# Hand-synchronised pre-norm block: linear attention, top-2 routing into 128-row slots, and a pipelined expert feed-forward

A Trainium2 kernel in raw Bass, reviewed for correctness before it was run.

## The reference

~~~python
import numpy as np
import jax
import jax.numpy as jnp
def _softmax(x, axis=-1):
    return jax.nn.softmax(x, axis=axis)
def _gelu(x):
    return jax.nn.gelu(x, approximate=True)
def _silu(x):
    return jax.nn.silu(x)
def _sigmoid(x):
    return jax.nn.sigmoid(x)
def _layernorm(x, axis=-1, eps=1e-05):
    m = jnp.mean(x, axis=axis, keepdims=True)
    v = jnp.var(x, axis=axis, keepdims=True)
    return (x - m) / jnp.sqrt(v + eps)
def _scatter_add(tgt, idx, src, axis=0):
    return tgt.at[idx].add(src)
def _segment_sum(src, seg, n):
    return jax.ops.segment_sum(src, seg, n)
kernel_name = 'mk_seq_preln_d1_jaxref_r4_b33e4a'
def setup_inputs(seed: int=0):
    np.random.seed(seed)
    _w = jnp.asarray
    def _L0_attn_setup():
        import jax, jax.numpy as jnp
        import numpy as np
        EMB = 512
        HEADS = 16
        HEAD_DIM = EMB // HEADS
        SCALE = float(np.sqrt(HEAD_DIM))
        SRMS_SCALE = 1.0 / float(np.sqrt(HEAD_DIM))
        def _srms_norm(x, scale):
            xf = x.astype(jnp.float32)
            norm = jnp.linalg.norm(xf * scale, axis=-1, keepdims=True)
            norm = jnp.maximum(norm, 1e-12)
            return (xf / norm).astype(x.dtype)
        key = jax.random.key(seed)
        ks = jax.random.split(key, 6)
        B, L = (4, 1024)
        std = 1.0 / np.sqrt(EMB)
        return {'x': jax.random.normal(ks[0], (B, L, EMB), dtype=jnp.float32), 'wq': jax.random.normal(ks[1], (EMB, EMB), dtype=jnp.float32) * std, 'wk': jax.random.normal(ks[2], (EMB, EMB), dtype=jnp.float32) * std, 'wv': jax.random.normal(ks[3], (EMB, EMB), dtype=jnp.float32) * std, 'wu': jax.random.normal(ks[4], (EMB, EMB), dtype=jnp.float32) * std, 'wo': jax.random.normal(ks[5], (EMB, EMB), dtype=jnp.float32) * std}
    _L0_attn_in = _L0_attn_setup()
    def _L0_ffn_setup():
        import jax, jax.numpy as jnp
        import numpy as np
        TOP_K = 2
        def moe_forward(x, w_gate_router, w_gate_proj, w_up_proj, w_down_proj):
            E = w_gate_router.shape[0]
            scores = jnp.einsum('bsd,ed->bse', x, w_gate_router)
            topk_scores, topk_idx = jax.lax.top_k(scores, TOP_K)
            topk_probs = jax.nn.softmax(topk_scores, axis=-1)
            weights = jnp.sum(topk_probs[..., None] * jax.nn.one_hot(topk_idx, E, dtype=x.dtype), axis=-2)
            gate = jnp.einsum('bsd,efd->bsef', x, w_gate_proj)
            up = jnp.einsum('bsd,efd->bsef', x, w_up_proj)
            hidden = jax.nn.silu(gate) * up
            out = jnp.einsum('bsef,edf,bse->bsd', hidden, w_down_proj, weights)
            return out
        key = jax.random.key(seed)
        k1, k2, k3, k4, k5 = jax.random.split(key, 5)
        B, S, D, E, F = (2, 256, 512, 8, 192)
        scale_in = 1.0 / np.sqrt(D)
        scale_ff = 1.0 / np.sqrt(F)
        return {'x': jax.random.normal(k1, (B, S, D), dtype=jnp.float32), 'w_gate_router': jax.random.normal(k2, (E, D), dtype=jnp.float32) * scale_in, 'w_gate_proj': jax.random.normal(k3, (E, F, D), dtype=jnp.float32) * scale_in, 'w_up_proj': jax.random.normal(k4, (E, F, D), dtype=jnp.float32) * scale_in, 'w_down_proj': jax.random.normal(k5, (E, D, F), dtype=jnp.float32) * scale_ff}
    _L0_ffn_in = _L0_ffn_setup()
    _d = {'L0_attn_x': _L0_attn_in['x'], 'L0_attn_wq': _L0_attn_in['wq'], 'L0_attn_wk': _L0_attn_in['wk'], 'L0_attn_wv': _L0_attn_in['wv'], 'L0_attn_wu': _L0_attn_in['wu'], 'L0_attn_wo': _L0_attn_in['wo'], 'L0_ffn_w_gate_router': _L0_ffn_in['w_gate_router'], 'L0_ffn_w_gate_proj': _L0_ffn_in['w_gate_proj'], 'L0_ffn_w_up_proj': _L0_ffn_in['w_up_proj'], 'L0_ffn_w_down_proj': _L0_ffn_in['w_down_proj']}
    _x0 = _d['L0_attn_x']
    _d['L0_attn_x'] = jax.random.normal(jax.random.fold_in(jax.random.key(seed), 1), (2, 1024, 512), dtype=_x0.dtype)
    del _x0
    return _d
def reference(L0_attn_x, L0_attn_wq, L0_attn_wk, L0_attn_wv, L0_attn_wu, L0_attn_wo, L0_ffn_w_gate_router, L0_ffn_w_gate_proj, L0_ffn_w_up_proj, L0_ffn_w_down_proj):
    def _L0_attn_ref(x, wq, wk, wv, wu, wo):
        import jax, jax.numpy as jnp
        import numpy as np
        EMB = 512
        HEADS = 16
        HEAD_DIM = EMB // HEADS
        SCALE = float(np.sqrt(HEAD_DIM))
        SRMS_SCALE = 1.0 / float(np.sqrt(HEAD_DIM))
        def _srms_norm(x, scale):
            xf = x.astype(jnp.float32)
            norm = jnp.linalg.norm(xf * scale, axis=-1, keepdims=True)
            norm = jnp.maximum(norm, 1e-12)
            return (xf / norm).astype(x.dtype)
        B, L, D = x.shape
        H, hd = (HEADS, HEAD_DIM)
        def proj(w):
            t = jnp.einsum('bld,ed->ble', x, w)
            return t.reshape(B, L, H, hd).transpose(0, 2, 1, 3)
        Q = jax.nn.relu(proj(wq)) / SCALE
        K = jax.nn.relu(proj(wk)) / SCALE
        V = proj(wv)
        U = jax.nn.silu(proj(wu))
        KV = jnp.einsum('bhld,bhle->bhde', K, V)
        O = jnp.einsum('bhld,bhde->bhle', Q, KV)
        O = _srms_norm(O, SRMS_SCALE) * U
        O = O.transpose(0, 2, 1, 3).reshape(B, L, D)
        return jnp.einsum('bld,ed->ble', O, wo)
    def _L0_ffn_ref(x, w_gate_router, w_gate_proj, w_up_proj, w_down_proj):
        import jax, jax.numpy as jnp
        import numpy as np
        TOP_K = 2
        def moe_forward(x, w_gate_router, w_gate_proj, w_up_proj, w_down_proj):
            E = w_gate_router.shape[0]
            scores = jnp.einsum('bsd,ed->bse', x, w_gate_router)
            topk_scores, topk_idx = jax.lax.top_k(scores, TOP_K)
            topk_probs = jax.nn.softmax(topk_scores, axis=-1)
            weights = jnp.sum(topk_probs[..., None] * jax.nn.one_hot(topk_idx, E, dtype=x.dtype), axis=-2)
            gate = jnp.einsum('bsd,efd->bsef', x, w_gate_proj)
            up = jnp.einsum('bsd,efd->bsef', x, w_up_proj)
            hidden = jax.nn.silu(gate) * up
            out = jnp.einsum('bsef,edf,bse->bsd', hidden, w_down_proj, weights)
            return out
        return moe_forward(x, w_gate_router, w_gate_proj, w_up_proj, w_down_proj)
    x = L0_attn_x
    x = x + _L0_attn_ref(_layernorm(x, axis=-1), L0_attn_wq, L0_attn_wk, L0_attn_wv, L0_attn_wu, L0_attn_wo)
    x = x + _L0_ffn_ref(_layernorm(x, axis=-1), L0_ffn_w_gate_router, L0_ffn_w_gate_proj, L0_ffn_w_up_proj, L0_ffn_w_down_proj)
    return x
_drawn_inputs = setup_inputs
def setup_inputs(seed=0):
    import zlib
    import numpy as np
    out = dict(_drawn_inputs(seed))
    spreads = {}
    factors = {}
    for name, (base, spread) in spreads.items():
        noise = np.random.default_rng([zlib.crc32(name.encode()), seed]).standard_normal(out[name].shape)
        drawn = base * np.exp(spread * noise) if base else spread * noise
        out[name] = jnp.asarray(drawn.astype(out[name].dtype))
    for name, factor in factors.items():
        out[name] = (out[name] * factor).astype(out[name].dtype)
    return out
~~~

## The kernel

A first version; none has passed the check yet.

The kernel runs LayerNorm, 16-head linear attention with RMS-normalised and gated output, then a top-2 mixture of experts, all in raw Bass with explicit semaphores. Attention streams each batch through rotating PSUM banks. Routing ranks tokens with triangular and all-ones matmuls, assigns each (token, choice) pair a slot in an expert-sorted list of 39 tiles, and inverts that map with a one-hot matmul. Each 128-slot tile then runs one dynamically indexed expert, and the two results per token are gathered and combined with the residual.

~~~python
from contextlib import ExitStack
import concourse.bass as bass
from concourse import mybir
ALU = mybir.AluOpType
ACT = mybir.ActivationFunctionType
F32 = mybir.dt.float32
BF16 = mybir.dt.bfloat16
I32 = mybir.dt.int32
U32 = mybir.dt.uint32
AX_X = mybir.AxisListType.X
P = 128
D = 512
C = D // P
HD = 32
H = D // HD
G = P // HD
E = 8
F = 192
FP = 96
FH = F // FP
EPS = 1e-5
def attention_and_moe(nc, x, wqkvu, wo, wrouter, wgateup, wdown, h_dram, y_dram, out):
    T = x.shape[0]
    B = 2
    L = T // B
    NT = T // P
    TB = L // P
    BLK = 4
    NB = TB // BLK
    NPAIR = 2 * T
    NS = (NPAIR + E * (P - 1)) // P
    R2 = 2 * NT
    with ExitStack() as ctx:
        def sb(name, shape, dt=F32):
            return ctx.enter_context(nc.sbuf_tensor(name, shape, dt))
        def sem(name):
            return ctx.enter_context(nc.semaphore(name))
        w_attn = sb("w_attn", [P, 4, C, D])
        w_o = sb("w_o", [P, C, D])
        w_r = sb("w_r", [P, C, E])
        w_gu = sb("w_gu", [P, E, C * 2 * F])
        w_dn = w_attn[0:FP, :, :, :].rearrange("p a c n -> p (a c n)").rearrange("p (e n) -> p e n", e=E)
        rows = sb("rows", [P, NT, D])
        ident = sb("ident", [P, P])
        expo = sb("expo", [P, H])
        arena_size = 2 * C * BLK * P + C * L + TB * D + 4 * D + C * P + 2 * D + 4 * D + 4 * C * P
        arena = sb("arena", [P, arena_size])
        used = [0]
        def carve(n):
            used[0] += n
            assert used[0] <= arena_size, (used[0], arena_size)
            return arena[:, used[0] - n:used[0]]
        xT = carve(NB * C * BLK * P).rearrange("p (b c n) -> p b c n", b=NB, c=C)
        qT = carve(C * L).rearrange("p (c n) -> p c n", c=C)
        u = carve(TB * D).rearrange("p (t n) -> p t n", t=TB)
        k_sb = carve(2 * D).rearrange("p (b n) -> p b n", b=2)
        v_sb = carve(2 * D).rearrange("p (b n) -> p b n", b=2)
        kv_bd = carve(C * P).rearrange("p (c n) -> p c n", c=C)
        xn = carve(2 * D).rearrange("p (b n) -> p b n", b=2)
        sq = k_sb
        att = carve(2 * D).rearrange("p (b n) -> p b n", b=2)
        h_sb = carve(2 * D).rearrange("p (b n) -> p b n", b=2)
        attT = carve(2 * C * P).rearrange("p (b c n) -> p b c n", b=2, c=C)
        hT = carve(2 * C * P).rearrange("p (b c n) -> p b c n", b=2, c=C)
        used[0] = 0
        xg = carve(2 * D).rearrange("p (b n) -> p b n", b=2)
        xgT = carve(2 * C * P).rearrange("p (b c n) -> p b c n", b=2, c=C)
        sg = carve(2 * F).rearrange("p (b n) -> p b n", b=2)
        hid = carve(2 * F).rearrange("p (b n) -> p b n", b=2)
        hidT = carve(2 * FH * P).rearrange("p (b c n) -> p b c n", b=2, c=FH)
        y_sb = carve(2 * D).rearrange("p (b n) -> p b n", b=2)
        ya = carve(4 * D).rearrange("p (b n) -> p b n", b=4)
        yb = carve(4 * D).rearrange("p (b n) -> p b n", b=4)
        hot = [carve(NT * E).rearrange("p (t e) -> p t e", t=NT) for _ in range(2)]
        slot_all = carve(NT * E).rearrange("p (t e) -> p t e", t=NT)
        picked = carve(NT * E).rearrange("p (t e) -> p t e", t=NT)
        above = carve(E * NT).rearrange("p (e k) -> p e k", e=E)
        before = carve(NS * E).rearrange("p (s e) -> p s e", s=NS)
        iota_hi = carve(R2 * NS).rearrange("p (r s) -> p r s", r=R2)
        iota_lo = carve(P)
        hit_lo = carve(R2 * P // 2).bitcast(BF16).rearrange("p (r n) -> p r n", r=R2)
        hit_hi = carve(R2 * NS).rearrange("p (r s) -> p r s", r=R2)
        id_hi = carve(R2 * NS).bitcast(BF16).rearrange("p (r a s) -> p r a s", r=R2, a=2)
        bstat = sb("bstat", [P, BLK, 6])
        mv = sb("mv", [P, BLK, 2])
        rstd = sb("rstd", [P, 2, BLK])
        ss = sb("ss", [P, 2, H])
        rn = sb("rn", [P, 2, H])
        rn_in = sb("rn_in", [P, H])
        scores = sb("scores", [P, NT, E])
        top = sb("top", [P, NT, E])
        top_id = sb("top_id", [P, NT, E], U32)
        top_idf = sb("top_idf", [P, 2, NT])
        mask = sb("mask", [P, NT, E], BF16)
        iota_e = sb("iota_e", [P, E])
        thresh = sb("thresh", [P, NT])
        upto = sb("upto", [P, E, E])
        js = sb("js", [P, NS])
        nums = sb("nums", [P, 4, E])
        slotf = sb("slotf", [P, 2, NT])
        slot = sb("slot", [P, 2, NT], I32)
        lo_i = sb("lo_i", [P, 2, NT], I32)
        hi_i = sb("hi_i", [P, 2, NT], I32)
        lo_f = sb("lo_f", [P, 2 * NT])
        hi_f = sb("hi_f", [P, 2 * NT])
        part = sb("part", [P, 1])
        tile_no = sb("tile_no", [P, NT])
        tri = sb("tri", [P, P], BF16)
        ones = sb("ones", [P, P], BF16)
        token_f = sb("token_f", [P, 2, NS])
        token = sb("token", [P, NS], U32)
        expert_f = sb("expert_f", [P, NS])
        expert = sb("expert", [P, NS], I32)
        pick = sb("pick", [P, 2], U32)
        gap = sb("gap", [P, NT])
        egap = sb("egap", [P, NT])
        prob = sb("prob", [P, 2, NT])
        ps = [ctx.enter_context(nc.psum_tensor(f"ps{i}", [P, 512], F32)) for i in range(8)]
        tp = ps[0:2]
        pj = ps[2:5]
        kv_ps = ps[5]
        o_ps = ps[6:8]
        s_x = [sem(f"x_loaded{i}") for i in range(NB)]
        s_w = [sem(f"w_loaded_{n}") for n in "qkvuo"]
        s_wr = sem("router_loaded")
        s_wgu = sem("gateup_loaded")
        s_wdn = sem("down_loaded")
        s_const = sem("constants_made")
        s_bst = sem("stats_made")
        s_var = sem("var_made")
        s_rsi = sem("rstd_base_made")
        s_rstd = sem("rstd_made")
        s_xn = sem("xn_made")
        s_h = sem("h_made")
        s_hsaved = [sem(f"h_saved{i}") for i in range(2)]
        s_tp = sem("transposed")
        s_tpst = sem("transposed_stored")
        s_kvf = sem("k_or_v_filled")
        s_kvs = sem("k_or_v_stored")
        s_uf, s_us = sem("u_filled"), sem("u_stored")
        s_qf, s_qs = sem("q_filled"), sem("q_stored")
        s_kvused = sem("kv_used")
        s_sts = sem("state_stored")
        s_of = sem("o_filled")
        s_sq = sem("squares_made")
        s_ss = sem("square_sums_made")
        s_rni = sem("norm_base_made")
        s_rn = sem("norm_made")
        s_a1 = sem("normed")
        s_att = sem("gated")
        s_pf, s_x1 = sem("attn_out_filled"), sem("x1_made")
        s_rf, s_sc = sem("scores_filled"), sem("scores_stored")
        s_v = sem("routing_step_vector")
        s_cnt = sem("ranks_filled")
        s_eg = sem("exp_made")
        s_tok = sem("tokens_filled")
        s_route = sem("routing_made")
        s_pick = sem("pick_made")
        s_xg = [sem(f"gathered{i}") for i in range(2)]
        s_xgt, s_xgs = sem("slots_transposed"), sem("slots_stored")
        s_guf, s_sg, s_hid = sem("gateup_filled"), sem("silu_made"), sem("hidden_made")
        s_ht, s_hts = sem("hidden_transposed"), sem("hidden_stored")
        s_yf, s_ys = sem("y_filled"), sem("y_stored")
        s_ysv = [sem(f"y_saved{i}") for i in range(2)]
        s_cpick = sem("combine_pick_made")
        s_ya = [sem(f"y_gathered{i}") for i in range(4)]
        s_c1, s_c2 = sem("first_choice_added"), sem("second_choice_added")
        s_out = [sem(f"out_saved{i}") for i in range(4)]
        STEPS_B = TB + 5
        tp_order, pj_order = [], []
        tp_order += [("x", t) for t in range(BLK)]
        for i in range(TB):
            pj_order += [("k", i), ("v", i), ("u", i)]
            if i + BLK < TB:
                tp_order.append(("x", i + BLK))
            if i % BLK == BLK - 1:
                pj_order += [("q", (i // BLK) * C + c) for c in range(C)]
        for s in range(STEPS_B):
            if 2 <= s < TB + 2:
                tp_order.append(("a", s - 2))
                pj_order.append(("p", s - 2))
            if 4 <= s < TB + 4:
                tp_order.append(("h", s - 4))
            if 5 <= s < TB + 5:
                pj_order.append(("r", s - 5))
        NTP, NPJ = len(tp_order), len(pj_order)
        assert NTP % 2 == 0 and NPJ % 3 == 0
        tp_at = {key: n for n, key in enumerate(tp_order)}
        pj_at = {key: n for n, key in enumerate(pj_order)}
        PJ_STORE = {"k": (s_kvs, 2 * TB, lambda i: 2 * i + 1), "v": (s_kvs, 2 * TB, lambda i: 2 * i + 2),
                    "u": (s_us, TB, lambda i: i + 1), "q": (s_qs, NB * C, lambda i: i + 1),
                    "p": (s_x1, TB, lambda i: i + 1), "r": (s_sc, TB, lambda i: i + 1)}
        def pj_bank(key):
            return pj[pj_at[key] % 3]
        def tp_bank(key):
            return tp[tp_at[key] % 2]
        block = ctx.enter_context(nc.Block())
        @block.sync
        def _(sp):
            xb = x.rearrange("(g t p) n -> g p t n", p=P, t=BLK)
            sp.dma_start(rows[:, 0:BLK, :], xb[0]).then_inc(s_x[0], 16)
            sp.dma_start(w_attn[:, 1], wqkvu[1]).then_inc(s_w[1], 16)
            sp.dma_start(w_attn[:, 2], wqkvu[2]).then_inc(s_w[2], 16)
            sp.dma_start(w_attn[:, 3], wqkvu[3]).then_inc(s_w[3], 16)
            sp.dma_start(rows[:, BLK:2 * BLK, :], xb[1]).then_inc(s_x[1], 16)
            sp.dma_start(w_attn[:, 0], wqkvu[0]).then_inc(s_w[0], 16)
            sp.dma_start(w_o[:], wo).then_inc(s_w[4], 16)
            sp.dma_start(w_r[:], wrouter).then_inc(s_wr, 16)
            for k in range(NB):
                sp.wait_ge(s_x[k], 16)
                sp.dma_start(rows[:, (NB + k) * BLK:(NB + k + 1) * BLK, :], xb[NB + k]).then_inc(s_x[k], 16)
            sp.dma_start(w_gu[:], wgateup).then_inc(s_wgu, 16)
            with sp.Fori(0, NT // 2) as i:
                for k in range(2):
                    sp.wait_ge(s_h, 2 * i + k + 1)
                    sp.dma_start(h_dram[bass.ds((2 * i + k) * P, P), :], h_sb[:, k, :]).then_inc(s_hsaved[k], 16)
            sp.wait_ge(s_qf, B * NB * C)
            sp.wait_ge(s_uf, B * TB)
            sp.dma_start(w_dn, wdown).then_inc(s_wdn, 16)
            with sp.Fori(0, NS // 2) as i:
                for k in range(2):
                    sp.wait_ge(s_ys, 2 * i + k + 1)
                    sp.dma_start(y_dram[bass.ds((2 * i + k) * P, P), :], y_sb[:, k, :]).then_inc(s_ysv[k], 16)
            sp.wait_ge(s_ys, NS)
            sp.dma_start(y_dram[(NS - 1) * P:NS * P, :], y_sb[:, 0, :]).then_inc(s_ysv[0], 16)
            with sp.Fori(0, NT // 4) as i:
                for k in range(4):
                    sp.wait_ge(s_c2, 4 * i + k + 1)
                    sp.dma_start(out[bass.ds((4 * i + k) * P, P), :], ya[:, k, :]).then_inc(s_out[k], 16)
            for k in range(4):
                sp.wait_ge(s_out[k], 16 * (NT // 4))
        @block.gpsimd
        def _(pool):
            def made(ins):
                ins.then_inc(s_const, 1)
            made(nc.gpsimd.memset(ident[:], 0.0))
            made(nc.gpsimd.memset(expo[:], -0.5))
            made(nc.gpsimd.memset(tri[:], 0.0))
            made(nc.gpsimd.memset(ones[:], 1.0))
            pool.wait_ge(s_const, 4)
            made(nc.gpsimd.affine_select(out=ident[:], in_=ident[:], compare_op=ALU.not_equal, fill=1.0,
                                         base=0, pattern=[[-1, P]], channel_multiplier=1))
            made(nc.gpsimd.affine_select(out=tri[:], in_=tri[:], compare_op=ALU.is_ge, fill=1.0,
                                         base=0, pattern=[[-1, P]], channel_multiplier=1))
            made(nc.gpsimd.iota(part[:], pattern=[[0, 1]], base=0, channel_multiplier=1,
                                allow_small_or_imprecise_dtypes=True))
            made(nc.gpsimd.iota(tile_no[:], pattern=[[1, NT]], base=0, channel_multiplier=0,
                                allow_small_or_imprecise_dtypes=True))
            made(nc.gpsimd.iota(iota_e[:], pattern=[[1, E]], base=0, channel_multiplier=0,
                                allow_small_or_imprecise_dtypes=True))
            made(nc.gpsimd.iota(thresh[:], pattern=[[P, NT]], base=0, channel_multiplier=0,
                                allow_small_or_imprecise_dtypes=True))
            made(nc.gpsimd.iota(js[:], pattern=[[1, NS]], base=0, channel_multiplier=0,
                                allow_small_or_imprecise_dtypes=True))
            made(nc.gpsimd.memset(upto[:], 1.0))
            pool.wait_ge(s_const, 12)
            made(nc.gpsimd.affine_select(out=upto[:], in_=upto[:], compare_op=ALU.is_ge, fill=0.0,
                                         base=0, pattern=[[1, E], [-1, E]], channel_multiplier=0))
            def inverse_root(out_ap, in_ap, n, steps, done):
                nc.gpsimd.tensor_tensor(out_ap, in_ap, expo[:, 0:n], ALU.pow).then_inc(done, 1)
            with pool.Fori(0, B) as b:
                for g in range(NB):
                    pool.wait_ge(s_rsi, b * (NB + TB) + g + 1)
                    inverse_root(rstd[:, g % 2, :], rstd[:, g % 2, :], BLK, None, s_rstd)
                for s in range(STEPS_B):
                    if s < TB:
                        pool.wait_ge(s_ss, b * TB + s + 1)
                        pool.nop(nofuse=True)
                        nc.gpsimd.tensor_scalar(rn_in[:], ss[:, s % 2, :], 1e-24, 1024.0, ALU.max, ALU.mult)\
                            .then_inc(s_rni, 1)
                        pool.wait_ge(s_rni, b * TB + s + 1)
                        inverse_root(rn[:, s % 2, :], rn_in[:], H, None, s_rn)
                    if 2 <= s < TB + 2:
                        j = s - 2
                        pool.wait_ge(s_rsi, b * (NB + TB) + NB + j + 1)
                        inverse_root(rstd[:, j % 2, 0:1], rstd[:, j % 2, 0:1], 1, None, s_rstd)
            pool.wait_ge(s_v, 1)
            nc.gpsimd.iota(iota_hi[:], pattern=[[0, R2], [1, NS]], base=0, channel_multiplier=0,
                           allow_small_or_imprecise_dtypes=True).then_inc(s_const, 1)
            nc.gpsimd.iota(iota_lo[:], pattern=[[1, P]], base=0, channel_multiplier=0,
                           allow_small_or_imprecise_dtypes=True).then_inc(s_const, 1)
            def gather(j, k, first):
                if not first:
                    pool.wait_ge(s_xg[k], 16 * ((j - k) // 2))
                    pool.wait_ge(s_xgt, j - 1)
                nc.gpsimd.tensor_copy(pick[:, k:k + 1], token[:, bass.ds(j, 1)]).then_inc(s_pick, 1)
                pool.wait_ge(s_pick, j + 1)
                nc.gpsimd.indirect_dma_start(
                    out=xg[:, k, :], out_offset=None, in_=h_dram,
                    in_offset=bass.IndirectOffsetOnAxis(ap=pick[:, k:k + 1], axis=0)).then_inc(s_xg[k], 16)
            pool.wait_ge(s_route, 1)
            for k in range(2):
                pool.wait_ge(s_hsaved[k], 16 * (NT // 2))
            for j in range(2):
                gather(j, j, True)
            with pool.Fori(1, NS // 2) as i:
                for k in range(2):
                    jj = pool.snap(2 * i + k)
                    pool.wait_ge(s_xg[k], 16 * i)
                    pool.wait_ge(s_xgt, 2 * i + k - 1)
                    nc.gpsimd.tensor_copy(pick[:, k:k + 1], token[:, bass.ds(jj, 1)]).then_inc(s_pick, 1)
                    pool.wait_ge(s_pick, jj + 1)
                    pool.nop(nofuse=True)
                    nc.gpsimd.indirect_dma_start(
                        out=xg[:, k, :], out_offset=None, in_=h_dram,
                        in_offset=bass.IndirectOffsetOnAxis(ap=pick[:, k:k + 1], axis=0)).then_inc(s_xg[k], 16)
            gather(NS - 1, 0, False)
            pool.wait_ge(s_ysv[0], 16 * ((NS + 1) // 2))
            pool.wait_ge(s_ysv[1], 16 * (NS // 2))
            for t in range(NT):
                k = t % 4
                if t >= 4:
                    pool.wait_ge(s_out[k], 16 * (t // 4))
                for r, dst in ((0, ya), (1, yb)):
                    nc.gpsimd.indirect_dma_start(
                        out=dst[:, k, :], out_offset=None, in_=y_dram,
                        in_offset=bass.IndirectOffsetOnAxis(ap=slot[:, r, t:t + 1].bitcast(U32), axis=0))\
                        .then_inc(s_ya[k], 16)
        @block.scalar
        def _(act):
            def store_tp(b, key, dst):
                n = tp_at[key]
                act.wait_ge(s_tp, b * NTP + n + 1)
                nc.scalar.activation(dst, tp_bank(key)[:].rearrange("p (c n) -> p c n", c=C), ACT.Copy)\
                    .then_inc(s_tpst, 1)
            with act.Fori(0, B) as b:
                for t in range(BLK):
                    store_tp(b, ("x", t), xT[:, 0, :, t * P:(t + 1) * P])
                for i in range(TB):
                    act.wait_ge(s_uf, b * TB + i + 1)
                    nc.scalar.activation(u[:, i, :], pj_bank(("u", i))[:], ACT.Silu).then_inc(s_us, 1)
                    if i + BLK < TB:
                        n = i + BLK
                        store_tp(b, ("x", n), xT[:, n // BLK, :, (n % BLK) * P:(n % BLK + 1) * P])
                    if i % BLK == BLK - 1:
                        g = i // BLK
                        for c in range(C):
                            act.wait_ge(s_qf, b * NB * C + g * C + c + 1)
                            nc.scalar.activation(qT[:, c, g * BLK * P:(g + 1) * BLK * P],
                                                 pj_bank(("q", g * C + c))[:], ACT.Relu).then_inc(s_qs, 1)
                for s in range(STEPS_B):
                    if s < TB:
                        act.wait_ge(s_of, b * TB + s + 1)
                        act.wait_ge(s_ss, b * TB + max(s - 1, 0))
                        nc.scalar.activation(sq[:, s % 2, :], o_ps[s % 2][:], ACT.Square,
                                             scale=1.0 / (HD * HD ** 0.5)).then_inc(s_sq, 1)
                    if 2 <= s < TB + 2:
                        j = s - 2
                        act.wait_ge(s_pf, b * TB + max(j - 1, 0))
                        store_tp(b, ("a", j), attT[:, j % 2])
                    if 4 <= s < TB + 4:
                        j = s - 4
                        act.wait_ge(s_rf, b * TB + max(j - 1, 0))
                        store_tp(b, ("h", j), hT[:, j % 2])
            act.wait_ge(s_v, 3)
            nc.scalar.activation(egap[:], gap[:], ACT.Exp).then_inc(s_eg, 1)
            def store_x(j, k):
                act.wait_ge(s_xgt, j + 1)
                nc.scalar.activation(xgT[:, k], ps[k][:].rearrange("p (c n) -> p c n", c=C), ACT.Copy)\
                    .then_inc(s_xgs, 1)
            def silu(j, k, first):
                act.wait_ge(s_guf, j + 1)
                if not first:
                    act.wait_ge(s_hid, j - 1)
                nc.scalar.activation(sg[:, k, :], ps[2 + k][:, 0:F], ACT.Silu).then_inc(s_sg, 1)
            store_x(0, 0)
            silu(0, 0, True)
            store_x(1, 1)
            silu(1, 1, True)
            store_x(2, 0)
            with act.Fori(1, NS // 2) as i:
                silu(2 * i, 0, False)
                store_x(2 * i + 1, 1)
                silu(2 * i + 1, 1, False)
                store_x(2 * i + 2, 0)
            silu(NS - 1, 0, False)
        @block.vector
        def _(dve):
            def normalise(b, i):
                g, t = i // BLK, i % BLK
                dve.wait_ge(s_tp, b * NTP + (tp_at[("x", i - 2)] + 1 if i >= 2 else 0))
                nc.vector.tensor_scalar(xn[:, i % 2, :], rows[:, bass.ds(b * TB + i, 1), :]
                                        .rearrange("p a n -> p (a n)"), mv[:, t, 0:1],
                                        rstd[:, g % 2, t:t + 1], ALU.subtract, ALU.mult).then_inc(s_xn, 1)
            with dve.Fori(0, B) as b:
                for g in range(NB):
                    dve.wait_ge(s_x[g], 16 * b + 16)
                    dve.nop(nofuse=True)
                    for t in range(BLK):
                        nc.vector.bn_stats(bstat[:, t, :], rows[:, bass.ds(b * TB + g * BLK + t, 1), :]
                                           .rearrange("p a n -> p (a n)")).then_inc(s_bst, 1)
                    dve.wait_ge(s_bst, b * 2 * TB + (g + 1) * BLK)
                    dve.nop(nofuse=True)
                    for t in range(BLK):
                        nc.vector.bn_aggr(mv[:, t, :], bstat[:, t, :]).then_inc(s_var, 1)
                    dve.wait_ge(s_var, b * 2 * TB + (g + 1) * BLK)
                    nc.vector.tensor_scalar(rstd[:, g % 2, :], mv[:, :, 1], EPS, None, ALU.add).then_inc(s_rsi, 1)
                    dve.wait_ge(s_rstd, b * (NB + TB) + g + 1)
                    for i in range(g * BLK, min((g + 1) * BLK, BLK + 2)):
                        normalise(b, i)
                for i in range(TB):
                    dve.wait_ge(s_kvused, b * TB + max(i - 1, 0))
                    dve.wait_ge(s_kvf, b * 2 * TB + 2 * i + 1)
                    nc.vector.tensor_scalar(k_sb[:, i % 2, :], pj_bank(("k", i))[:], 0.0, None, ALU.max)\
                        .then_inc(s_kvs, 1)
                    dve.wait_ge(s_kvf, b * 2 * TB + 2 * i + 2)
                    nc.vector.tensor_copy(v_sb[:, i % 2, :], pj_bank(("v", i))[:]).then_inc(s_kvs, 1)
                    if i + BLK + 2 < TB:
                        normalise(b, i + BLK + 2)
                nc.vector.memset(kv_bd[:], 0.0).then_inc(s_sts, 1)
                dve.wait_ge(s_sts, b * (1 + G) + 1)
                dve.wait_ge(s_kvused, b * TB + TB)
                for q in range(G):
                    src = kv_ps[q * HD:(q + 1) * HD, :].rearrange("p (c n) -> p c n", c=C)
                    nc.vector.tensor_copy(kv_bd[q * HD:(q + 1) * HD, :, q * HD:(q + 1) * HD],
                                          src[:, :, q * HD:(q + 1) * HD]).then_inc(s_sts, 1)
                for s in range(STEPS_B):
                    if s < TB:
                        dve.wait_ge(s_sq, b * TB + s + 1)
                        nc.vector.tensor_reduce(ss[:, s % 2, :], sq[:, s % 2, :].rearrange("p (h e) -> p h e", e=HD),
                                                axis=AX_X, op=ALU.add).then_inc(s_ss, 1)
                        dve.wait_ge(s_rn, b * TB + s + 1)
                        if s >= 2:
                            dve.wait_ge(s_tp, b * NTP + tp_at[("a", s - 2)] + 1)
                        nc.vector.tensor_tensor(
                            att[:, s % 2, :].rearrange("p (h e) -> p h e", e=HD),
                            o_ps[s % 2][:].rearrange("p (h e) -> p h e", e=HD),
                            rn[:, s % 2, :].unsqueeze(2).to_broadcast([P, H, HD]), ALU.mult).then_inc(s_a1, 1)
                        dve.wait_ge(s_a1, b * TB + s + 1)
                        dve.wait_ge(s_us, b * TB + s + 1)
                        nc.vector.tensor_tensor(att[:, s % 2, :], att[:, s % 2, :], u[:, s, :], ALU.mult)\
                            .then_inc(s_att, 1)
                    if 2 <= s < TB + 2:
                        j = s - 2
                        row = rows[:, bass.ds(b * TB + j, 1), :].rearrange("p a n -> p (a n)")
                        dve.wait_ge(s_pf, b * TB + j + 1)
                        nc.vector.tensor_tensor(row, pj_bank(("p", j))[:], row, ALU.add).then_inc(s_x1, 1)
                        dve.wait_ge(s_x1, b * TB + j + 1)
                        dve.nop(nofuse=True)
                        nc.vector.bn_stats(bstat[:, 0, :], row).then_inc(s_bst, 1)
                        dve.wait_ge(s_bst, b * 2 * TB + TB + j + 1)
                        dve.nop(nofuse=True)
                        nc.vector.bn_aggr(mv[:, 0, :], bstat[:, 0, :]).then_inc(s_var, 1)
                        dve.wait_ge(s_var, b * 2 * TB + TB + j + 1)
                        nc.vector.tensor_scalar(rstd[:, j % 2, 0:1], mv[:, 0, 1:2], EPS, None, ALU.add)\
                            .then_inc(s_rsi, 1)
                        dve.wait_ge(s_rstd, b * (NB + TB) + NB + j + 1)
                        if j >= 2:
                            dve.wait_ge(s_tp, b * NTP + tp_at[("h", j - 2)] + 1)
                        dve.wait_ge(s_hsaved[j % 2], 16 * (b * (TB // 2) + j // 2))
                        nc.vector.tensor_scalar(h_sb[:, j % 2, :], row, mv[:, 0, 0:1], rstd[:, j % 2, 0:1],
                                                ALU.subtract, ALU.mult).then_inc(s_h, 1)
                    if 5 <= s < TB + 5:
                        j = s - 5
                        dve.wait_ge(s_rf, b * TB + j + 1)
                        nc.vector.tensor_copy(scores[:, bass.ds(b * TB + j, 1), :].rearrange("p a e -> p (a e)"),
                                              pj_bank(("r", j))[:, 0:E]).then_inc(s_sc, 1)
            steps = [0]
            def step(ins):
                steps[0] += 1
                ins.then_inc(s_v, 1)
                dve.wait_ge(s_v, steps[0])
            dve.wait_ge(s_sc, B * TB)
            step(nc.vector.tensor_copy(top[:, :, :], scores[:, :, :]))
            for t in range(NT):
                last = nc.vector.max(top[:, t, :], scores[:, t, :])
            step(last)
            step(nc.vector.tensor_tensor(gap[:], top[:, :, 1], top[:, :, 0], ALU.subtract))
            for t in range(NT):
                last = nc.vector.max_index(top_id[:, t, :], top[:, t, :], scores[:, t, :])
            step(last)
            step(nc.vector.tensor_copy(top_idf[:], top_id[:, :, 0:2].rearrange("p t r -> p r t")))
            for r in range(2):
                last = nc.vector.tensor_tensor(hot[r], iota_e[:].unsqueeze(1).to_broadcast([P, NT, E]),
                                               top_idf[:, r, :].unsqueeze(2).to_broadcast([P, NT, E]), ALU.is_equal)
            step(last)
            step(nc.vector.tensor_tensor(mask[:], hot[0], hot[1], ALU.add))
            dve.wait_ge(s_cnt, 1)
            step(nc.vector.tensor_copy(nums[:, 0, :], ps[1][:, 0:E]))
            step(nc.vector.tensor_tensor(above, nums[:, 0, :].unsqueeze(2).to_broadcast([P, E, NT]),
                                         thresh[:].unsqueeze(1).to_broadcast([P, E, NT]), ALU.is_gt))
            step(nc.vector.tensor_reduce(nums[:, 1, :], above, axis=AX_X, op=ALU.add))
            step(nc.vector.tensor_tensor(before[:, 0:E, :], nums[:, 1, :].unsqueeze(1).to_broadcast([P, E, E]),
                                         upto[:], ALU.mult))
            step(nc.vector.tensor_reduce(nums[:, 2, :], before[:, 0:E, :], axis=AX_X, op=ALU.add))
            step(nc.vector.tensor_tensor(nums[:, 3, :], nums[:, 2, :], nums[:, 1, :], ALU.subtract))
            step(nc.vector.tensor_scalar(nums[:, 3, :], nums[:, 3, :], float(P), None, ALU.mult))
            step(nc.vector.tensor_tensor(slot_all, ps[0][:, 0:NT * E].rearrange("p (t e) -> p t e", t=NT),
                                         nums[:, 3, :].unsqueeze(1).to_broadcast([P, NT, E]), ALU.add))
            for r in range(2):
                step(nc.vector.tensor_tensor(picked, slot_all, hot[r], ALU.mult))
                step(nc.vector.tensor_reduce(slotf[:, r, :], picked, axis=AX_X, op=ALU.add))
            step(nc.vector.tensor_copy(slot[:], slotf[:]))
            nc.vector.tensor_scalar(lo_i[:], slot[:], P - 1, None, ALU.bitwise_and)
            step(nc.vector.tensor_scalar(hi_i[:], slot[:], P.bit_length() - 1, None, ALU.logical_shift_right))
            nc.vector.tensor_copy(lo_f[:], lo_i[:].rearrange("p r t -> p (r t)"))
            step(nc.vector.tensor_copy(hi_f[:], hi_i[:].rearrange("p r t -> p (r t)")))
            dve.wait_ge(s_const, 15)
            nc.vector.tensor_tensor(hit_lo, iota_lo.unsqueeze(1).to_broadcast([P, R2, P]),
                                    lo_f[:].unsqueeze(2).to_broadcast([P, R2, P]), ALU.is_equal)
            step(nc.vector.tensor_tensor(hit_hi, iota_hi, hi_f[:].unsqueeze(2).to_broadcast([P, R2, NS]),
                                         ALU.is_equal))
            nc.vector.tensor_scalar(id_hi[:, :, 0, :], hit_hi, part[:], None, ALU.mult)
            for r in range(2):
                last = nc.vector.tensor_tensor(id_hi[:, r * NT:(r + 1) * NT, 1, :], hit_hi[:, r * NT:(r + 1) * NT, :],
                                               tile_no[:].unsqueeze(2).to_broadcast([P, NT, NS]), ALU.mult)
            step(last)
            step(nc.vector.tensor_tensor(before, nums[:, 2, :].unsqueeze(1).to_broadcast([P, NS, E]),
                                         js[:].unsqueeze(2).to_broadcast([P, NS, E]), ALU.is_le))
            step(nc.vector.tensor_reduce(expert_f[:], before, axis=AX_X, op=ALU.add))
            step(nc.vector.tensor_scalar(expert[:], expert_f[:], float(E - 1), None, ALU.min))
            dve.wait_ge(s_eg, 1)
            step(nc.vector.tensor_scalar(gap[:], egap[:], 1.0, None, ALU.add))
            step(nc.vector.reciprocal(prob[:, 0, :], gap[:]))
            step(nc.vector.tensor_tensor(prob[:, 1, :], prob[:, 0, :], egap[:], ALU.mult))
            dve.wait_ge(s_tok, 1)
            step(nc.vector.tensor_copy(token_f[:], ps[2][:, 0:2 * NS].rearrange("p (a s) -> p a s", a=2)))
            nc.vector.scalar_tensor_tensor(out=token[:], in0=token_f[:, 1, :], scalar=float(P), in1=token_f[:, 0, :],
                                           op0=ALU.mult, op1=ALU.add).then_inc(s_route, 1)
            def hidden(j, k, first):
                dve.wait_ge(s_sg, j + 1)
                if not first:
                    dve.wait_ge(s_ht, j - 1)
                nc.vector.tensor_tensor(hid[:, k, :], ps[2 + k][:, F:2 * F], sg[:, k, :], ALU.mult)\
                    .then_inc(s_hid, 1)
            def store_hidden(j, k, first):
                dve.wait_ge(s_ht, j + 1)
                if not first:
                    dve.wait_ge(s_yf, j - 1)
                nc.vector.tensor_copy(hidT[0:FP, k], ps[4 + k][0:FP, 0:FH * P].rearrange("p (c n) -> p c n", c=FH))\
                    .then_inc(s_hts, 1)
            def store_y(j, k, saved):
                dve.wait_ge(s_yf, j + 1)
                if saved is not None:
                    dve.wait_ge(s_ysv[k], 16 * saved)
                nc.vector.tensor_copy(y_sb[:, k, :], ps[6 + k][:]).then_inc(s_ys, 1)
            hidden(0, 0, True)
            hidden(1, 1, True)
            store_hidden(0, 0, True)
            for j in (2, 3):
                hidden(j, j % 2, False)
                store_hidden(j - 1, (j - 1) % 2, j < 3)
                store_y(j - 2, j % 2, None)
            with dve.Fori(2, NS // 2) as i:
                for k in range(2):
                    hidden(2 * i + k, k, False)
                    store_hidden(2 * i + k - 1, 1 - k, False)
                    store_y(2 * i + k - 2, k, i - 1)
            hidden(NS - 1, 0, False)
            store_hidden(NS - 2, 1, False)
            store_y(NS - 3, 0, (NS - 3) // 2)
            store_hidden(NS - 1, 0, False)
            store_y(NS - 2, 1, (NS - 2) // 2)
            store_y(NS - 1, 0, (NS - 1) // 2)
            for t in range(NT):
                k = t % 4
                dve.wait_ge(s_ya[k], 32 * (t // 4 + 1))
                nc.vector.scalar_tensor_tensor(out=ya[:, k, :], in0=ya[:, k, :], scalar=prob[:, 0, t:t + 1],
                                               in1=rows[:, t, :], op0=ALU.mult, op1=ALU.add).then_inc(s_c1, 1)
                dve.wait_ge(s_c1, t + 1)
                nc.vector.scalar_tensor_tensor(out=ya[:, k, :], in0=yb[:, k, :], scalar=prob[:, 1, t:t + 1],
                                               in1=ya[:, k, :], op0=ALU.mult, op1=ALU.add).then_inc(s_c2, 1)
        @block.tensor
        def _(pe):
            pe.wait_ge(s_const, 13)
            def free_pj(b, key):
                n = pj_at[key]
                if n >= 3:
                    kind, i = pj_order[n - 3]
                    s, per, place = PJ_STORE[kind]
                    pe.wait_ge(s, b * per + place(i))
                else:
                    kind, i = pj_order[NPJ - 3 + n]
                    s, per, _ = PJ_STORE[kind]
                    pe.wait_ge(s, b * per)
            def transpose_tile(b, key, src):
                n = tp_at[key]
                pe.wait_ge(s_tpst, b * NTP + max(n - 1, 0))
                for c in range(C):
                    last = nc.tensor.transpose(tp_bank(key)[:, c * P:(c + 1) * P], src[:, c * P:(c + 1) * P], ident[:])
                last.then_inc(s_tp, 1)
            def stored(b, key):
                pe.wait_ge(s_tpst, b * NTP + tp_at[key] + 1)
            def project(b, key, w, lhs, filled):
                free_pj(b, key)
                for c in range(C):
                    last = nc.tensor.matmul(pj_bank(key)[:], lhs(c), w(c), start=(c == 0), stop=(c == C - 1))
                last.then_inc(filled, 1)
            def state(b, i):
                pe.wait_ge(s_kvs, b * 2 * TB + 2 * i + 2)
                if i == 0:
                    pe.wait_ge(s_sts, b * (1 + G))
                for c in range(C):
                    last = nc.tensor.matmul(kv_ps[:, c * P:(c + 1) * P], k_sb[:, i % 2, c * P:(c + 1) * P],
                                            v_sb[:, i % 2, c * P:(c + 1) * P], start=(i == 0 and c == 0),
                                            stop=(i == TB - 1 and c == C - 1), skip_group_check=True)
                last.then_inc(s_kvused, 1)
            with pe.Fori(0, B) as b:
                for t in range(BLK):
                    pe.wait_ge(s_xn, b * TB + t + 1)
                    transpose_tile(b, ("x", t), xn[:, t % 2, :])
                for i in range(TB):
                    g, o = i // BLK, (i % BLK) * P
                    stored(b, ("x", i))
                    for n, (name, filled) in enumerate((("k", s_kvf), ("v", s_kvf), ("u", s_uf))):
                        pe.wait_ge(s_w[n + 1], 16)
                        project(b, (name, i), lambda c, n=n: w_attn[:, n + 1, c, :],
                                lambda c: xT[:, g, c, o:o + P], filled)
                        if name == "k" and i > 0:
                            state(b, i - 1)
                    if i + BLK < TB:
                        pe.wait_ge(s_xn, b * TB + i + BLK + 1)
                        transpose_tile(b, ("x", i + BLK), xn[:, i % 2, :])
                    if i % BLK == BLK - 1:
                        pe.wait_ge(s_w[0], 16)
                        for m in range(C):
                            project(b, ("q", g * C + m), lambda c: xT[:, g, c, :],
                                    lambda c, m=m: w_attn[:, 0, c, m * P:(m + 1) * P], s_qf)
                state(b, TB - 1)
                pe.wait_ge(s_qs, b * NB * C + NB * C)
                pe.wait_ge(s_sts, b * (1 + G) + 1 + G)
                for s in range(STEPS_B):
                    if s < TB:
                        pe.wait_ge(s_a1, b * TB + max(s - 1, 0))
                        for c in range(C):
                            last = nc.tensor.matmul(o_ps[s % 2][:, c * P:(c + 1) * P], qT[:, c, s * P:(s + 1) * P],
                                                    kv_bd[:, c, :], start=True, stop=True)
                        last.then_inc(s_of, 1)
                    if 2 <= s < TB + 2:
                        j = s - 2
                        pe.wait_ge(s_att, b * TB + j + 1)
                        transpose_tile(b, ("a", j), att[:, j % 2, :])
                        stored(b, ("a", j))
                        pe.wait_ge(s_w[4], 16)
                        project(b, ("p", j), lambda c: w_o[:, c, :], lambda c: attT[:, j % 2, c, :], s_pf)
                    if 4 <= s < TB + 4:
                        j = s - 4
                        pe.wait_ge(s_h, b * TB + j + 1)
                        transpose_tile(b, ("h", j), h_sb[:, j % 2, :])
                    if 5 <= s < TB + 5:
                        j = s - 5
                        stored(b, ("h", j))
                        pe.wait_ge(s_wr, 16)
                        free_pj(b, ("r", j))
                        for c in range(C):
                            last = nc.tensor.matmul(pj_bank(("r", j))[:, 0:E], hT[:, j % 2, c, :], w_r[:, c, :],
                                                    start=(c == 0), stop=(c == C - 1))
                        last.then_inc(s_rf, 1)
            pe.wait_ge(s_v, 7)
            m2 = mask[:].rearrange("p t e -> p (t e)")
            nc.tensor.matmul(ps[0][:, 0:NT * E], tri[:], m2, start=True, stop=True)
            for t in range(1, NT):
                nc.tensor.matmul(ps[0][:, t * E:NT * E], ones[:], m2[:, 0:(NT - t) * E], start=False,
                                 stop=True, skip_group_check=True)
            for t in range(NT):
                last = nc.tensor.matmul(ps[1][:, 0:E], ones[:], mask[:, t, :], start=(t == 0), stop=(t == NT - 1))
            last.then_inc(s_cnt, 1)
            pe.wait_ge(s_v, 23)
            for r in range(R2):
                last = nc.tensor.matmul(ps[2][:, 0:2 * NS], hit_lo[:, r, :],
                                        id_hi[:, r, :, :].rearrange("p a s -> p (a s)"),
                                        start=(r == 0), stop=(r == R2 - 1))
            last.then_inc(s_tok, 1)
            def transpose_slots(j, k, gathers, first):
                pe.wait_ge(s_xg[k], 16 * gathers)
                if not first:
                    pe.wait_ge(s_xgs, j - 1)
                for c in range(C):
                    last = nc.tensor.transpose(ps[k][:, c * P:(c + 1) * P], xg[:, k, c * P:(c + 1) * P], ident[:])
                last.then_inc(s_xgt, 1)
            def gate_up(j, k, first):
                e = pe.value_load(expert[0:1, bass.ds(j, 1)], min_val=0, max_val=E - 1)
                pe.wait_ge(s_xgs, j + 1)
                if not first:
                    pe.wait_ge(s_hid, j - 1)
                for c in range(C):
                    last = nc.tensor.matmul(ps[2 + k][:, 0:2 * F], xgT[:, k, c, :],
                                            w_gu[:, bass.ds(e, 1), c * 2 * F:(c + 1) * 2 * F]
                                            .rearrange("p a n -> p (a n)"),
                                            start=(c == 0), stop=(c == C - 1))
                last.then_inc(s_guf, 1)
            def transpose_hidden(j, k, first):
                pe.wait_ge(s_hid, j + 1)
                if not first:
                    pe.wait_ge(s_hts, j - 1)
                for c in range(FH):
                    last = nc.tensor.transpose(ps[4 + k][0:FP, c * P:(c + 1) * P], hid[:, k, c * FP:(c + 1) * FP],
                                               ident[:])
                last.then_inc(s_ht, 1)
            def down(j, k, first):
                e = pe.value_load(expert[0:1, bass.ds(j, 1)], min_val=0, max_val=E - 1)
                pe.wait_ge(s_hts, j + 1)
                if not first:
                    pe.wait_ge(s_ys, j - 1)
                for c in range(FH):
                    last = nc.tensor.matmul(ps[6 + k][:], hidT[0:FP, k, c, :],
                                            w_dn[:, bass.ds(e, 1), c * D:(c + 1) * D]
                                            .rearrange("p a n -> p (a n)"),
                                            start=(c == 0), stop=(c == FH - 1))
                last.then_inc(s_yf, 1)
            pe.wait_ge(s_route, 1)
            pe.wait_ge(s_wgu, 16)
            transpose_slots(0, 0, 1, True)
            gate_up(0, 0, True)
            transpose_slots(1, 1, 1, True)
            gate_up(1, 1, True)
            transpose_hidden(0, 0, True)
            transpose_slots(2, 0, 2, False)
            pe.wait_ge(s_wdn, 16)
            for j in (2, 3):
                gate_up(j, j % 2, False)
                transpose_hidden(j - 1, 1 - j % 2, j < 3)
                transpose_slots(j + 1, 1 - j % 2, (j + 1) // 2 + 1, False)
                down(j - 2, j % 2, True)
            with pe.Fori(2, NS // 2) as i:
                gate_up(2 * i, 0, False)
                transpose_hidden(2 * i - 1, 1, False)
                transpose_slots(2 * i + 1, 1, i + 1, False)
                down(2 * i - 2, 0, False)
                gate_up(2 * i + 1, 1, False)
                transpose_hidden(2 * i, 0, False)
                transpose_slots(2 * i + 2, 0, i + 2, False)
                down(2 * i - 1, 1, False)
            gate_up(NS - 1, 0, False)
            transpose_hidden(NS - 2, 1, False)
            down(NS - 3, 0, False)
            transpose_hidden(NS - 1, 0, False)
            down(NS - 2, 1, False)
            down(NS - 1, 0, False)
def kernel(**inputs):
    import numpy as np
    import concourse.bacc as bacc
    from concourse.bass_utils import run_bass_kernel_spmd
    def at(name):
        return np.asarray(inputs["L0_" + name])
    def chunks(w):
        return w.T.reshape(C, P, w.shape[0]).transpose(1, 0, 2)
    x = at("attn_x")
    T = x.shape[0] * x.shape[1]
    slots = (2 * T + E * (P - 1)) // P * P
    gate, up, dn = at("ffn_w_gate_proj"), at("ffn_w_up_proj"), at("ffn_w_down_proj")
    gateup = np.concatenate([gate, up], axis=1)
    arrays = {
        "x": x.reshape(T, D),
        "wqkvu": np.stack([chunks(at("attn_" + n)) for n in ("wq", "wk", "wv", "wu")]),
        "wo": chunks(at("attn_wo")),
        "wrouter": chunks(at("ffn_w_gate_router")),
        "wgateup": np.stack([chunks(gateup[e]) for e in range(E)], axis=1).reshape(P, E, C * 2 * F),
        "wdown": dn.transpose(0, 2, 1).reshape(E, FH, FP, D).transpose(2, 0, 1, 3).reshape(FP, E, FH * D),
    }
    arrays = {k: np.ascontiguousarray(v) for k, v in arrays.items()}
    nc = bacc.Bacc("TRN2", target_bir_lowering=False, num_devices=1)
    args = {k: nc.dram_tensor("in_" + k, v.shape, mybir.dt.from_np(v.dtype), kind="ExternalInput").ap()
            for k, v in arrays.items()}
    h_dram = nc.dram_tensor("h_rows", (T, D), F32, kind="Internal").ap()
    y_dram = nc.dram_tensor("y_rows", (slots, D), F32, kind="Internal").ap()
    out = nc.dram_tensor("out", (T, D), F32, kind="ExternalOutput").ap()
    attention_and_moe(nc, h_dram=h_dram, y_dram=y_dram, out=out, **args)
    r = run_bass_kernel_spmd(nc, [{"in_" + k: v for k, v in arrays.items()}], core_ids=[0])
    return r.results[0]["out"].reshape(x.shape)
~~~

## The check

The check is the build for the chip, then a run in the instruction-level simulator with its race detector on. The run must end, and the outputs must be finite and agree with the reference within bounds. The ways it can end:

A. it passes
B. a data race: two accesses to the same memory (SBUF, PSUM or DRAM) that nothing orders, a PSUM bank conflict among them
C. a semaphore race: a wait that different increments can meet, or an increment or clear that is not ordered with a wait and can change what the wait sees
D. deadlock or hang: instructions wait on each other for ever, whether the build finds the cycle, the simulator stops, or the run times out
E. NaN or inf turns up in an output or on the way
F. wrong values: finite, but they differ from the reference by more than the check allows
G. a read of memory that was never written or still holds another tile's data, or an access out of bounds
H. the build refuses the kernel: no space, an operand or instruction that the hardware rules do not allow, or a check of the builder such as low-precision accumulation
I. the chip stops the program with an error

## The review, before the run

Sizes: T=2048, NT=16, TB=8, NB=2, NS=39, R2=32. SBUF comes to about 209 kB per partition against about 212,800 bytes. The first arena layout uses exactly 19,968 floats and the second ends at 15,320, so space is not the issue.

**Attention, safe.**
- `NTP`=24 and `NPJ`=48 keep bank rotation aligned across both trips. `free_pj` waits for the store of entry n-3, and on wrap for r5..r7 of the previous batch.
- `transpose_tile` waits for n-1 stores, which frees bank n%2.
- `s_bst` and `s_var` rise by 16 per batch, `s_rsi` and `s_rstd` by 10, `s_sts` by 5. All waits use those strides.
- `k_sb` is reused after `s_kvused` reaches i-1. `sq` aliases it, but ACT waits on `s_of`, which follows the last `state`.
- `h_sb` waits for both the transpose and `s_hsaved` before reuse.
- Stepping the 13 trips of the second half, every wait points to an earlier step of another engine, or to work of the same step that does not itself depend on the waiting one, so no cycle appears.
- `kv_ps` uses `start` only at i=0, c=0. By the Trainium skill's PSUM page that clears the whole bank's bits, so the other column groups overwrite first and then add.

**Numerics, safe.** The square scale 1/(32·√32), the factor 1024 and the power -0.5 reproduce the SRMS norm. `tri` gives an exclusive prefix. 39 tiles cover the worst case of (4096+8·127)/128. Token parts up to 127 and 15 are exact in bf16.

**Expert pipeline, safe.** The `s_ysv` totals are 20·16 and 19·16, as Pool waits. `store_y` save counts of i-1, 18, 18 and 19 match each buffer's earlier uses. `xg`, `pick`, `xgT`, `sg`, `hid` and `hidT` each have a reuse wait. The `wdown` load over `w_attn` follows the last q and u projections.

**Routing counter, the least trusted place.** `step` adds one to `s_v` per call, and other engines wait on literal numbers, so the calls must be counted:
- 1 `top` copy, 2 `max`, 3 `gap`, 4 `max_index`, 5 `top_idf`, 6 `hot`, 7 `mask`. ACT's wait of 3 and PE's wait of 7 are right.
- 8 `nums` 0, 9 `above`, 10 `nums` 1, 11 `before`, 12 `nums` 2, 13 subtract, 14 multiply, 15 `slot_all`.
- 16 to 19 are `picked` and `slotf`, twice.
- 20 `slot`, 21 `hi_i` (`lo_i` unstepped), 22 `hi_f` (`lo_f` unstepped), 23 `hit_hi` (`hit_lo` unstepped).
- 24 is the second plane of `id_hi`. The first plane, `id_hi[:, :, 0, :]`, is written between 23 and 24.

PE then executes `pe.wait_ge(s_v, 23)` and issues the token matmul, whose moving operand is `id_hi[:, r, :, :]`. The value 23 proves only that `hit_lo` and `hit_hi` are complete. All three DVE writes of `id_hi` are issued after that increment, and step 24 is what reports them.

PE has no other wait between its rank matmuls and this one. `s_cnt` runs from PE to DVE and gives no order in the needed direction. The later `s_tok` wait on DVE comes after the `id_hi` writes and cannot protect the read.

The read and the writes of `id_hi` are therefore unordered, and the bad order is the likely one: PE can start as soon as `hit_hi` finishes, while DVE still has 1,248 elements per partition to write for plane 0 and 2×624 for plane 1.

The stale bytes are floats 14,072 to 15,320 of the arena, formerly the end of `v_sb`, `kv_bd` and part of `xn`, seen as bf16. Garbage token numbers would reach the gather if execution continued. The race detector should object first, at the matmul against the `id_hi` writes. The wait needs 24.

Remaining doubts are builder acceptance of `ALU.pow` on GpSimd and of two indirect DMAs sharing `s_ya[k]`. The latter waits for the full 32 per use.

Chances: A 3%, B 86%, C 2%, D 2%, E 1%, F 1%, G 1%, H 3%, I 1%.

Forecast: B

## The result

The version produced NaN or inf.

~~~text
NonfiniteError: arena has 17 nan elements, 0.1702724358974359%
~~~

## The repair

A later version passed the same check. Against the failing version:

~~~diff
--- before.py
+++ after.py
@@ -150,6 +150,7 @@
         s_att = sem("gated")
         s_pf, s_x1 = sem("attn_out_filled"), sem("x1_made")
         s_rf, s_sc = sem("scores_filled"), sem("scores_stored")
+        GAP_MADE, MASK_MADE, IDS_MADE = 3, 7, 24
         s_v = sem("routing_step_vector")
         s_cnt = sem("ranks_filled")
         s_eg = sem("exp_made")
@@ -352,7 +353,7 @@
                         j = s - 4
                         act.wait_ge(s_rf, b * TB + max(j - 1, 0))
                         store_tp(b, ("h", j), hT[:, j % 2])
-            act.wait_ge(s_v, 3)
+            act.wait_ge(s_v, GAP_MADE)
             nc.scalar.activation(egap[:], gap[:], ACT.Exp).then_inc(s_eg, 1)
             def store_x(j, k):
                 act.wait_ge(s_xgt, j + 1)
@@ -466,6 +467,7 @@
                 last = nc.vector.max(top[:, t, :], scores[:, t, :])
             step(last)
             step(nc.vector.tensor_tensor(gap[:], top[:, :, 1], top[:, :, 0], ALU.subtract))
+            assert steps[0] == GAP_MADE
             for t in range(NT):
                 last = nc.vector.max_index(top_id[:, t, :], top[:, t, :], scores[:, t, :])
             step(last)
@@ -475,6 +477,7 @@
                                                top_idf[:, r, :].unsqueeze(2).to_broadcast([P, NT, E]), ALU.is_equal)
             step(last)
             step(nc.vector.tensor_tensor(mask[:], hot[0], hot[1], ALU.add))
+            assert steps[0] == MASK_MADE
             dve.wait_ge(s_cnt, 1)
             step(nc.vector.tensor_copy(nums[:, 0, :], ps[1][:, 0:E]))
             step(nc.vector.tensor_tensor(above, nums[:, 0, :].unsqueeze(2).to_broadcast([P, E, NT]),
@@ -505,6 +508,7 @@
                 last = nc.vector.tensor_tensor(id_hi[:, r * NT:(r + 1) * NT, 1, :], hit_hi[:, r * NT:(r + 1) * NT, :],
                                                tile_no[:].unsqueeze(2).to_broadcast([P, NT, NS]), ALU.mult)
             step(last)
+            assert steps[0] == IDS_MADE
             step(nc.vector.tensor_tensor(before, nums[:, 2, :].unsqueeze(1).to_broadcast([P, NS, E]),
                                          js[:].unsqueeze(2).to_broadcast([P, NS, E]), ALU.is_le))
             step(nc.vector.tensor_reduce(expert_f[:], before, axis=AX_X, op=ALU.add))
@@ -646,7 +650,7 @@
                             last = nc.tensor.matmul(pj_bank(("r", j))[:, 0:E], hT[:, j % 2, c, :], w_r[:, c, :],
                                                     start=(c == 0), stop=(c == C - 1))
                         last.then_inc(s_rf, 1)
-            pe.wait_ge(s_v, 7)
+            pe.wait_ge(s_v, MASK_MADE)
             m2 = mask[:].rearrange("p t e -> p (t e)")
             nc.tensor.matmul(ps[0][:, 0:NT * E], tri[:], m2, start=True, stop=True)
             for t in range(1, NT):
@@ -655,7 +659,7 @@
             for t in range(NT):
                 last = nc.tensor.matmul(ps[1][:, 0:E], ones[:], mask[:, t, :], start=(t == 0), stop=(t == NT - 1))
             last.then_inc(s_cnt, 1)
-            pe.wait_ge(s_v, 23)
+            pe.wait_ge(s_v, IDS_MADE)
             for r in range(R2):
                 last = nc.tensor.matmul(ps[2][:, 0:2 * NS], hit_lo[:, r, :],
                                         id_hi[:, r, :, :].rearrange("p a s -> p (a s)"),
~~~

## Which parts matter

Each of these was run through the same check:

- only the part of the repair at lines 153 to 153 (from `s_v = sem("routing_step_vector")`) of the failing version: produced NaN or inf, as before
- the repair without its part at lines 355 to 355 (from `act.wait_ge(s_v, 3)`) of the failing version: passed the check
- the repair without its part at lines 469 to 469 (from `for t in range(NT):`) of the failing version: passed the check
- the repair without its part at lines 478 to 478 (from `dve.wait_ge(s_cnt, 1)`) of the failing version: passed the check
- the repair without its part at lines 508 to 508 (from `step(nc.vector.tensor_tensor(before, nums[:, 2, :].unsqueeze(1).to_bro`) of the failing version: passed the check
- the repair without its part at lines 649 to 658 (from `pe.wait_ge(s_v, 7)`) of the failing version: produced NaN or inf, as before

## Why

**Fault.** The tensor engine waits one step too early before the token matmul. It executes `pe.wait_ge(s_v, 23)` and then issues matmuls whose moving operand is `id_hi[:, r, :, :].rearrange("p a s -> p (a s)")`.

Each call of `step` on the vector engine adds one to `s_v`. Call 7 is `mask`, call 22 is `hi_f`, and call 23 is `hit_hi`. The unstepped write of `hit_lo` stands just before call 23.

All three writes of `id_hi` come after call 23:
- plane 0, `nc.vector.tensor_scalar(id_hi[:, :, 0, :], hit_hi, part[:], None, ALU.mult)`, which has no increment;
- the two halves of plane 1, in the loop over `r`, of which the last is reported by `step(last)`, call 24.

So 23 shows that the stationary operand `hit_lo` and the intermediate `hit_hi` exist, and nothing about `id_hi`. Nothing else holds the tensor engine back.

**How the message comes about.** 17 elements at 0.1702724358974359% means a view of 9,984 elements. That is 128 partitions × 78, and 78 is 2·`NS` with `NS` = 39. The view is one `id_hi[:, r, :, :]` slice, the moving operand of one token matmul. No other arena operand of the routing stage has that size.

`id_hi` occupies floats 14,072 to 15,320 of `arena`. In the attention layout those floats were the end of `v_sb`, then `kv_bd`, then part of `xn`. The slice for `r` = 0 covers 39 floats that all lie in `v_sb`.

Read as bf16, each old fp32 word gives two elements. One of them is the low 16 bits, which are mantissa bits of a projection result. If those bits are random, a bf16 exponent of all ones turns up about once in 256. With 4,992 low halves, about 19 NaN are expected, close to the 17 reported.

The NaN are therefore old attention data in another format. Had the bytes never been written, the NaN fill would cover far more than 17 elements.

**Repair.** The curing change is `pe.wait_ge(s_v, IDS_MADE)` with `IDS_MADE` = 24. The tensor engine now waits until the last write of `id_hi` is reported, which is the missing order, so this is a cure. Leaving out the part at lines 649 to 658 brings the NaN back. That part also replaces 7 by `MASK_MADE`, but `MASK_MADE` is 7, so that change has no effect.

The line `GAP_MADE, MASK_MADE, IDS_MADE = 3, 7, 24` only supplies names, and alone it left the failure as before. `GAP_MADE` in the scalar block equals the old 3. Leaving out that change, or any one of the three asserts, still passed. The asserts guard the numbers while the code is built. Changing only `23` to `24` in place was not run.

**Not settled.** The message does not name the matmul, and `r` = 0 is inferred from the loop starting there. Nor does it show whether part of `id_hi` was already new. No run shows whether the race detector would have reported the same pair had the non-finite check not stopped the run.

## On a chip

It would very likely do harm on a chip: the Trainium skill's page "Trainium Architecture — The Big Picture" says the engines run independently unless a semaphore stands between them, and the code has none between the `id_hi` writes and the matmul. The matmul could then sum stale bytes into the token numbers that index the gather from `h_dram`. No chip run is shown.

## The review in hindsight

The review named the cause exactly and chose another letter. It counted the `step` calls, saw that 23 proves only `hit_lo` and `hit_hi`, located the stale floats and said "The wait needs 24", which is what the repair does.

The step that went wrong is "The race detector should object first". It assumed an order among the simulator's checks that nothing in the code shows, and gave E only 1%.

The review had also written that the stale bytes are "seen as bf16" but did not work out the values. `id_hi` is carved with `.bitcast(BF16)` over words that `v_sb` held as fp32. Counting 4,992 low halves at roughly one in 256 would have predicted some 19 NaN in the first matmul's operand, and so a non-finite value at the very read under suspicion.

## What to carry to other kernels

Where one engine waits on a literal count of another engine's steps, number the steps and check that the awaited one is no earlier than the step that reports the last of that engine's writes that the waiter's reads are meant to see, and does not report just an intermediate. A write without its own increment is covered at the earliest by the next reported step of the same engine. When buffers share an arena under different dtypes, ask what the old bytes are in the new format: fp32 leftovers read as bf16 can contain NaN, so an ordering fault can show up first as a non-finite value. Named step numbers with asserts beside the steps catch drift in the count, but the waiter must still use the right name.
